# A change to a kernel

A Trainium2 kernel in Tile for eight cores. Each change is traced through the code before it is run; then its result is given, and at the end why.

## The inputs

From the reference program:

~~~python
kernel_name = 'mk_sandwich_d1_jaxref_r4_7fc7d1'
_drawn_inputs = setup_float32
def setup_float32(seed: int=0):
    np.random.seed(seed)
    _w = jnp.asarray
    def _L0_attn_setup():
        import jax, jax.numpy as jnp
        import numpy as np
        B, S, D = (2, 512, 256)
        H = 16
        HD = D // H
        SCALE = HD ** (-0.5)
        key = jax.random.key(0)
        ks = jax.random.split(key, 9)
        init = lambda k, shape: jax.random.normal(k, shape, dtype=jnp.float32) * (1.0 / np.sqrt(shape[-1]))
        return {'x': jax.random.normal(ks[0], (B, S, D), dtype=jnp.float32), 'wq': init(ks[1], (D, D)), 'bq': jnp.zeros((D,), jnp.float32), 'wk': init(ks[2], (D, D)), 'bk': jnp.zeros((D,), jnp.float32), 'wv': init(ks[3], (D, D)), 'bv': jnp.zeros((D,), jnp.float32), 'wo': init(ks[4], (D, D)), 'bo': jnp.zeros((D,), jnp.float32)}
    _L0_attn_in = _L0_attn_setup()
    def _L0_ffn_setup():
        import jax, jax.numpy as jnp
        import numpy as np
        TOP_K = 2
        key = jax.random.key(0)
        ks = jax.random.split(key, 6)
        B, S, D, E = (8, 1024, 256, 8)
        s = 1.0 / np.sqrt(D)
        return {'x': jax.random.normal(ks[0], (B, S, D), dtype=jnp.float32), 'Wr': jax.random.normal(ks[1], (D, E), dtype=jnp.float32) * s, 'br': jnp.zeros((E,), dtype=jnp.float32), 'W1': jax.random.normal(ks[2], (E, D, D), dtype=jnp.float32) * s, 'b1': jnp.zeros((E, D), dtype=jnp.float32), 'W2': jax.random.normal(ks[3], (E, D, D), dtype=jnp.float32) * s, 'b2': jnp.zeros((E, D), dtype=jnp.float32)}
    _L0_ffn_in = _L0_ffn_setup()
    _d = {'L0_attn_x': _L0_attn_in['x'], 'L0_attn_wq': _L0_attn_in['wq'], 'L0_attn_bq': _L0_attn_in['bq'], 'L0_attn_wk': _L0_attn_in['wk'], 'L0_attn_bk': _L0_attn_in['bk'], 'L0_attn_wv': _L0_attn_in['wv'], 'L0_attn_bv': _L0_attn_in['bv'], 'L0_attn_wo': _L0_attn_in['wo'], 'L0_attn_bo': _L0_attn_in['bo'], 'L0_ffn_Wr': _L0_ffn_in['Wr'], 'L0_ffn_br': _L0_ffn_in['br'], 'L0_ffn_W1': _L0_ffn_in['W1'], 'L0_ffn_b1': _L0_ffn_in['b1'], 'L0_ffn_W2': _L0_ffn_in['W2'], 'L0_ffn_b2': _L0_ffn_in['b2']}
    _x0 = _d['L0_attn_x']
    _d['L0_attn_x'] = jax.random.normal(jax.random.fold_in(jax.random.key(0), 1), (4, 2048, 256), dtype=_x0.dtype)
    del _x0
    return _d
def setup_float32(seed=0):
    import zlib
    import numpy as np
    out = dict(_drawn_inputs(seed))
    spreads = {'L0_attn_bq': (0.0, 0.1),
     'L0_attn_bk': (0.0, 0.1),
     'L0_attn_bv': (0.0, 0.1),
     'L0_attn_bo': (0.0, 0.1),
     'L0_ffn_br': (0.0, 0.1),
     'L0_ffn_b1': (0.0, 0.1),
     'L0_ffn_b2': (0.0, 0.1)}
    factors = {}
    for name, (base, spread) in spreads.items():
        noise = np.random.default_rng([zlib.crc32(name.encode()), seed]).standard_normal(out[name].shape)
        drawn = base * np.exp(spread * noise) if base else spread * noise
        out[name] = jnp.asarray(drawn.astype(out[name].dtype))
    for name, factor in factors.items():
        out[name] = (out[name] * factor).astype(out[name].dtype)
    return out
def setup_inputs():
    return {k: jnp.asarray(v).astype(jnp.bfloat16) for k, v in setup_float32(0).items()}
~~~

## The kernel

This version passes the check below.

~~~python
import contextlib
from collections import deque
import ml_dtypes
import numpy as np
import concourse.bass as bass
import concourse.tile as tile
from concourse import mybir
from concourse.masks import make_identity
BF = mybir.dt.bfloat16
F32 = mybir.dt.float32
U32 = mybir.dt.uint32
ACTF = mybir.ActivationFunctionType
ALU = mybir.AluOpType
PSUM = bass.MemoryType.PSUM
ENG = mybir.EngineType
D = 256
H = 16
NU = 8
EPS = 1e-5
SBANKS = 3
SEGMENTS = [[0], [1, 2, 3, 4], [5, 6, 7]]
PHASES = [[0, 1, 2, 3, 4, 5], [6], [7]]
SENDS = [[0, 1, 2, 3, 4, 5], [6, 7]]
BIG = 3.0e38
def input_shard_spec():
    return {"L0_attn_x": (("core_a", "core_b"), None, None)}
def score_tiles():
    tiles, rot = [], 0
    for seg in SEGMENTS:
        streams = []
        for r in range(4):
            pieces = []
            for u in seg:
                for g in range(4):
                    pieces.append((u, 2 * u, 4 * g + r, 128, 0))
                for g in range(4):
                    pieces.append((u, 2 * u + 1, 4 * g + r, 64, 64))
                for j in range(2 * u):
                    for g in range(4):
                        pieces.append((u, j, 4 * g + r, 128, 0))
            banks, cur, used = [], [], 0
            for pc in pieces:
                if used + pc[3] > 512:
                    banks.append(cur)
                    cur, used = [], 0
                cur.append((used, pc))
                used += pc[3]
            banks.append(cur)
            streams.append(banks)
        order = []
        for i in range(max(len(s) for s in streams)):
            for r in range(4):
                if i < len(streams[r]):
                    order.append((r, streams[r][i]))
        tiles += [order[i : i + SBANKS] for i in range(0, len(order), SBANKS)]
    return tiles
def kernel(tc, ins, outs):
    nc = tc.nc
    out = outs[0]
    xs = ins["L0_attn_x"][0]
    with contextlib.ExitStack() as st:
        const = st.enter_context(tc.tile_pool(name="const", bufs=1))
        work = st.enter_context(tc.tile_pool(name="work", bufs=3))
        small = st.enter_context(tc.tile_pool(name="small", bufs=10))
        ppool = st.enter_context(tc.tile_pool(name="ppool", bufs=8))
        ps_s = st.enter_context(tc.tile_pool(name="ps_s", bufs=2, space=PSUM))
        ps_o = st.enter_context(tc.tile_pool(name="ps_o", bufs=1, space=PSUM))
        ps_m = st.enter_context(tc.tile_pool(name="ps_m", bufs=1, space=PSUM))
        st.enter_context(tc.manual_schedule(engines={ENG.PE, ENG.Activation, ENG.DVE, ENG.Pool}))
        xw = [const.tile([128, 2, D], BF, name=f"xw{i}") for i in range(8)]
        def load_x(i):
            src = xs[256 * i : 256 * i + 256, :]
            nc.sync.dma_start(out=xw[i][:], in_=src.rearrange("(j q) d -> q j d", q=128))
        wraw = {nm: const.tile([128, 2, D], BF, name=nm) for nm in ("wq", "wk", "wv", "wo")}
        def load_w(eng, nm):
            eng.dma_start(out=wraw[nm][:], in_=ins[f"L0_attn_{nm}"].rearrange("(k p) n -> p k n", p=128))
        braw = const.tile([1, 2, D], BF, name="braw")
        bv_bc = const.tile([128, D], BF, name="bv_bc")
        bo_bc = const.tile([128, D], BF, name="bo_bc")
        xown = const.tile([128, NU, D], BF, name="xown")
        x0row = const.tile([1, D], BF, name="x0row")
        wr_b = const.tile([128, 2, 8], BF, name="wr_b")
        br_b = const.tile([1, 8], BF, name="br_b")
        maskc = const.tile([128, 64], BF, name="maskc")
        load_w(nc.scalar, "wk")
        load_x(0)
        load_w(nc.sync, "wq")
        nc.gpsimd.dma_start(out=braw[:, 0, :], in_=ins["L0_attn_bq"][None, :])
        nc.gpsimd.dma_start(out=braw[:, 1, :], in_=ins["L0_attn_bk"][None, :])
        load_x(1)
        load_w(nc.sync, "wv")
        nc.sync.dma_start(out=bv_bc[:], in_=ins["L0_attn_bv"][None, :].to_broadcast([128, D]))
        k_ = np.arange(128)[:, None]
        q_ = np.arange(64)[None, :]
        mtab = np.stack([np.where(k_ <= q_, BIG, 0.0), np.where(k_ - 64 <= q_, BIG, 0.0)])
        mtab = nc.inline_tensor(mtab.astype(ml_dtypes.bfloat16), name="mtab")
        p_pe = nc.tensor.partition_id() % 2
        p_sp = nc.sync.partition_id() % 2
        nc.sync.dma_start(out=maskc[:], in_=mtab[bass.ds(p_sp, 1), :, :].rearrange("a p o -> p (a o)"))
        for i in range(2, 8):
            load_x(i)
        for v in range(2):
            src = xs.rearrange("(u s) d -> s u d", s=256)[bass.ds(p_sp * 64 + 128 * v, 64), :, :]
            nc.sync.dma_start(out=xown[64 * v : 64 * v + 64, :, :], in_=src)
        load_w(nc.sync, "wo")
        nc.sync.dma_start(out=bo_bc[:], in_=ins["L0_attn_bo"][None, :].to_broadcast([128, D]))
        nc.sync.dma_start(out=x0row[:], in_=xs[0:1, :])
        nc.sync.dma_start(out=wr_b[:], in_=ins["L0_ffn_Wr"].rearrange("(k p) n -> p k n", p=128))
        nc.sync.dma_start(out=br_b[:], in_=ins["L0_ffn_br"][None, :])
        one1 = const.tile([1, 1], F32, name="one1")
        nc.vector.memset(one1[:], 1.0)
        actw = const.tile([1, 1], F32, name="actw")
        nc.scalar.activation(actw[:], one1[:], ACTF.Exp)
        zer = const.tile([128, 512], BF, name="zer")
        nc.vector.memset(zer[:], 0.0)
        wpad = {nm: const.tile([128, 2, 4, 4, 32], BF, name=nm + "p") for nm in ("wk", "wq")}
        nc.vector.memset(wpad["wk"][:], 0.0)
        nc.vector.memset(wpad["wq"][:], 0.0)
        brow = const.tile([1, 2, 4, 4, 32], BF, name="brow")
        nc.gpsimd.memset(brow[:], 0.0)
        nc.gpsimd.memset(brow[:, 1, :, :, 16:17], 1.0)
        mhalf = const.tile([128, 8], F32, name="mhalf")
        nc.gpsimd.memset(mhalf[:], -0.5)
        one1b = const.tile([1, 1], BF, name="one1b")
        nc.gpsimd.memset(one1b[:], 1.0)
        ident = const.tile([128, 128], BF, name="ident")
        make_identity(nc, ident[:])
        idle = ps_s.tile([128, SBANKS, 512], F32, name="s_ps", tag="s")
        def dummy(n):
            for i in range(n):
                nc.tensor.matmul(idle[:, 0, :], lhsT=zer[:, 0:128], rhs=zer[:], start=True, stop=True)
        dummy(9)
        for i, nm in ((1, "wk"), (0, "wq")):
            for kd in range(2):
                nc.scalar.copy(
                    wpad[nm][:, kd, :, :, 0:16],
                    wraw[nm][:, kd, :].rearrange("p (g h e) -> p g h e", g=4, h=4),
                )
            nc.scalar.copy(
                brow[:, i, :, :, 0:16], braw[:, i, :].rearrange("o (g h e) -> o g h e", g=4, h=4)
            )
        bqk = const.tile([128, 2, 4], F32, name="bqk")
        def bias_cols():
            bps = ps_o.tile([128, 8], F32, name="bps", tag="o")
            for i in range(2):
                for g in range(4):
                    nc.tensor.matmul(
                        bps[:, i * 4 + g : i * 4 + g + 1],
                        lhsT=brow[:, i, g, :, :].rearrange("o h e -> o (h e)"),
                        rhs=one1b[:],
                        start=True,
                        stop=True,
                    )
            nc.vector.tensor_copy(bqk[:].rearrange("p a g -> p (a g)"), bps[:])
        def rstd_of(mv, n, eps=EPS):
            P = mv.shape[0]
            ve = small.tile([P, n], F32, name="ve", tag=f"ve{P}_{n}")
            rs = small.tile([P, n], F32, name="rs", tag=f"rs{P}_{n}")
            nc.gpsimd.tensor_scalar(ve[:], mv[:, :, 1], eps, None, ALU.add)
            nc.gpsimd.tensor_tensor(rs[:], ve[:], mhalf[0:P, 0:n], ALU.pow)
            return rs
        def stats(src_list):
            P = src_list[0].shape[0]
            n = len(src_list)
            mv = small.tile([P, n, 2], F32, name="mv", tag=f"mv{P}_{n}")
            for i, s in enumerate(src_list):
                bs = small.tile([P, 6], F32, name="bs", tag=f"bs{P}")
                nc.vector.bn_stats(bs[:], s)
                nc.vector.bn_aggr(mv[:, i, :], bs[:])
            return mv
        startup = [True, 0]
        def misc(shape, dt, name):
            startup[1] ^= 1
            if startup[0] and not startup[1]:
                return ps_o.tile(shape, dt, name=name, tag="o")
            return ps_m.tile(shape, dt, name=name, tag="m")
        KT = [[const.tile([128, 2, 256], BF, name=f"KT{i}_{a}") for a in range(2)] for i in range(8)]
        QT = [const.tile([128, 4, 128], BF, name=f"QT{i}") for i in range(8)]
        VA = [const.tile([128, 2, H, 32], BF, name=f"VA{i}") for i in range(8)]
        def project(i):
            mv = stats([xw[i][:, 0, :], xw[i][:, 1, :]])
            rs = rstd_of(mv, 2)
            yield 2, 0
            xn = work.tile([128, 2, D], BF, name="xn")
            for t in range(2):
                nc.vector.tensor_scalar(
                    xn[:, t, :], xw[i][:, t, :], mv[:, t, 0:1], rs[:, t : t + 1], ALU.subtract, ALU.mult
                )
            nc.gpsimd.memset(VA[i][:, :, :, 16:32], 1.0)
            yield 1, 1.0
            if i == 0:
                tp = ps_s.tile([128, 2, 256], BF, name="tp0", tag="s")
            else:
                tp = misc([128, 2, 256], BF, "tp")
            for kd in range(2):
                for t in range(2):
                    nc.tensor.transpose(
                        tp[:, kd, t * 128 : t * 128 + 128], xn[:, t, kd * 128 : kd * 128 + 128], ident[:]
                    )
            xT = work.tile([128, 2, 256], BF, name="xT")
            if i == 1:
                nc.scalar.copy(xT[:], tp[:])
            else:
                nc.vector.tensor_copy(xT[:], tp[:])
            own = xT[:].rearrange("p k (t v q) -> p k t v q", t=2, v=2)
            yield 1, 1.1
            def k_mm(kp, g):
                for kd in range(2):
                    nc.tensor.matmul(
                        kp,
                        lhsT=wpad["wk"][:, kd, g, :, :].rearrange("p h e -> p (h e)"),
                        rhs=xT[:, kd, :],
                        start=kd == 0,
                        stop=kd == 1,
                    )
            def q_mm(qp):
                for g in range(4):
                    for kd in range(2):
                        nc.tensor.matmul(
                            qp[:, g, :].rearrange("p (t q) -> p t q", t=2),
                            lhsT=wpad["wq"][:, kd, g, :, :].rearrange("p h e -> p (h e)"),
                            rhs=own[:, kd, :, bass.ds(p_pe, 1), :].rearrange("p t a q -> p t (a q)"),
                            start=kd == 0,
                            stop=kd == 1,
                        )
            def k_evac(kp, gp):
                nc.vector.tensor_tensor(
                    KT[i][gp][:],
                    kp,
                    bqk[:, 1, 2 * gp : 2 * gp + 2].unsqueeze(2).to_broadcast([128, 2, 256]),
                    ALU.add,
                )
            def q_evac(qp):
                nc.vector.tensor_tensor(
                    QT[i][:], qp, bqk[:, 0, :].unsqueeze(2).to_broadcast([128, 4, 128]), ALU.add
                )
            if i == 0:
                s1 = ps_s.tile([128, SBANKS, 512], F32, name="s_ps", tag="s")
                kp = s1[:, 0, :].rearrange("p (b t) -> p b t", b=2)
                k_mm(kp[:, 0, :], 2)
                k_mm(kp[:, 1, :], 3)
                k_evac(kp, 1)
                qp = ps_o.tile([128, 4, 128], F32, name="qp", tag="o")
                q_mm(qp)
                q_evac(qp)
                s2 = ps_s.tile([128, SBANKS, 512], F32, name="s_ps", tag="s")
                for g in range(2):
                    k_mm(s2[:, g, 0:256], g)
                    nc.scalar.activation(
                        KT[i][0][:, g, :],
                        s2[:, g, 0:256],
                        ACTF.Identity,
                        bias=bqk[:, 1, g : g + 1],
                    )
            else:
                qp = misc([128, 4, 128], F32, "qp")
                q_mm(qp[:])
                q_evac(qp[:])
                for gp in range(2):
                    yield 1, 1.2
                    kp = misc([128, 2, 256], F32, "kp")
                    for g2 in range(2):
                        k_mm(kp[:, g2, :], gp * 2 + g2)
                    k_evac(kp[:], gp)
            yield 1, 1.2
            vp = misc([128, 2, 256], F32, "vp")
            for t in range(2):
                for kd in range(2):
                    nc.tensor.matmul(
                        vp[:, t, :],
                        lhsT=xT[:, kd, t * 128 : t * 128 + 128],
                        rhs=wraw["wv"][:, kd, :],
                        start=kd == 0,
                        stop=kd == 1,
                    )
            nc.vector.tensor_tensor(
                VA[i][:, :, :, 0:16],
                vp[:].rearrange("p t (h e) -> p t h e", h=H),
                bv_bc[:].rearrange("p (h e) -> p h e", h=H).unsqueeze(1).to_broadcast([128, 2, H, 16]),
                ALU.add,
            )
        W1 = [const.tile([128, 2, D], BF, name=f"W1_{k}") for k in range(2)]
        W2 = [const.tile([128, 2, D], BF, name=f"W2_{k}") for k in range(2)]
        b1c = const.tile([128, 2, 2], BF, name="b1c")
        b1f = const.tile([128, 2, 2], F32, name="b1f")
        b2r = const.tile([128, 2, D], BF, name="b2r")
        b2s = const.tile([128, D], F32, name="b2s")
        def cols_of(row):
            ps = ps_m.tile([128, 2], F32, name="colp", tag="m")
            for k in range(2):
                nc.tensor.matmul(
                    ps[:, k : k + 1], lhsT=row[:, k * 128 : k * 128 + 128], rhs=one1[:], start=True, stop=True
                )
            c = work.tile([128, 2], F32, name="colc")
            nc.vector.tensor_copy(c[:], ps[:])
            return c
        def row_times(cols, w, n):
            ps = ps_m.tile([1, n], F32, name="rowp", tag="m")
            for k in range(2):
                nc.tensor.matmul(ps[:], lhsT=cols[:, k : k + 1], rhs=w[:, k, :], start=k == 0, stop=k == 1)
            return ps
        def route():
            wv32 = const.tile([128, 2, D], F32, name="wv32")
            wo32 = const.tile([128, 2, D], F32, name="wo32")
            wr32 = const.tile([128, 2, 8], F32, name="wr32")
            nc.gpsimd.tensor_copy(wv32[:], wraw["wv"][:])
            nc.gpsimd.tensor_copy(wo32[:], wraw["wo"][:])
            nc.gpsimd.tensor_copy(wr32[:], wr_b[:])
            mv = stats([x0row[:]])
            rs = rstd_of(mv, 1)
            yield 2, 0
            xn0 = work.tile([1, D], F32, name="lnrow")
            nc.vector.tensor_scalar(xn0[:], x0row[:], mv[:, 0, 0:1], rs[:, 0:1], ALU.subtract, ALU.mult)
            yield 3, 0.7
            c = cols_of(xn0)
            yield 2, 0.7
            v0 = work.tile([1, D], F32, name="v0")
            nc.vector.tensor_tensor(v0[:], row_times(c, wv32, D)[:], bv_bc[0:1, :], ALU.add)
            yield 2, 0.7
            c = cols_of(v0)
            yield 2, 0.7
            y0 = work.tile([1, D], F32, name="y0")
            nc.vector.tensor_tensor(y0[:], row_times(c, wo32, D)[:], bo_bc[0:1, :], ALU.add)
            yield 1, 0
            mv = stats([y0[:]])
            rs = rstd_of(mv, 1)
            yield 2, 0
            l0 = work.tile([1, D], F32, name="lnrow")
            nc.vector.tensor_scalar(l0[:], y0[:], mv[:, 0, 0:1], rs[:, 0:1], ALU.subtract, ALU.mult)
            x1 = work.tile([1, D], F32, name="x10")
            nc.vector.tensor_tensor(x1[:], l0[:], x0row[:], ALU.add)
            mv = stats([x1[:]])
            rs = rstd_of(mv, 1)
            yield 2, 0
            l1 = work.tile([1, D], F32, name="lnrow")
            nc.vector.tensor_scalar(l1[:], x1[:], mv[:, 0, 0:1], rs[:, 0:1], ALU.subtract, ALU.mult)
            yield 3, 0.7
            c = cols_of(l1)
            yield 2, 0.7
            sc = work.tile([1, 8], F32, name="sc")
            nc.vector.tensor_tensor(sc[:], row_times(c, wr32, 8)[:], br_b[:], ALU.add)
            mx = work.tile([1, 8], F32, name="mx")
            ix = const.tile([1, 8], U32, name="ix")
            nc.vector.max_with_indices(mx[:], ix[:], sc[:])
            for k in range(2):
                e = nc.values_load(ix[0:1, k : k + 1], engines=[ENG.SP], min_val=0, max_val=7)
                nc.sync.dma_start(
                    out=W1[k][:],
                    in_=ins["L0_ffn_W1"][bass.ds(e, 1), :, :].rearrange("a (k p) n -> p (a k) n", p=128),
                )
                nc.sync.dma_start(
                    out=W2[k][:],
                    in_=ins["L0_ffn_W2"][bass.ds(e, 1), :, :].rearrange("a (k p) n -> p (a k) n", p=128),
                )
                nc.sync.dma_start(
                    out=b1c[:, k, :],
                    in_=ins["L0_ffn_b1"][bass.ds(e, 1), :].rearrange("a (k p) -> p (a k)", p=128),
                    allow_slow_non_contiguous=True,
                )
                nc.sync.dma_start(
                    out=b2r[:, k, :], in_=ins["L0_ffn_b2"][bass.ds(e, 1), :].to_broadcast([128, D])
                )
            yield 5, 0
            nc.gpsimd.tensor_copy(b1f[:], b1c[:])
            nc.gpsimd.tensor_tensor(b2s[:], b2r[:, 0, :], b2r[:, 1, :], ALU.add)
        tiles = score_tiles()
        nt = len(tiles)
        onat = [const.tile([128, D], BF, name=f"onat{u}") for u in range(NU)]
        npieces = [sum(1 for tl in tiles for _, b in tl for _, pc in b if pc[0] == u) for u in range(NU)]
        need_pair = [max(pc[0] for _, b in tl for _, pc in b) for tl in tiles]
        pe_cols = [0]
        def emit_qk(t, fill=0):
            ps = ps_s.tile([128, SBANKS, 512], F32, name="s_ps", tag="s")
            while fill > 0:
                w = min(fill, 512)
                nc.tensor.matmul(ps[:, 0, 0:w], lhsT=zer[:, 0:128], rhs=zer[:, 0:w], start=True, stop=True)
                fill -= w
            n = max(len(b) for _, b in tiles[t])
            for s in range(n):
                for bi, (r, bank) in enumerate(tiles[t]):
                    if s < len(bank):
                        off, (u, j, h, w, q0) = bank[s]
                        g = h // 4
                        nc.tensor.matmul(
                            ps[:, bi, off : off + w],
                            lhsT=KT[j // 2][g // 2][32 * r : 32 * r + 32, g % 2, (j % 2) * 128 : (j % 2) * 128 + 128],
                            rhs=QT[u][32 * r : 32 * r + 32, g, q0 : q0 + w],
                            start=True,
                            stop=True,
                        )
            return ps
        def emit_exp(t, ps):
            pt = ppool.tile([128, SBANKS, 512], BF, name="pt")
            fills = [sum(pc[3] for _, pc in bank) for _, bank in tiles[t]]
            if all(f == fills[0] for f in fills):
                nb, f = len(fills), fills[0]
                nc.scalar.activation(pt[:, 0:nb, 0:f], ps[:, 0:nb, 0:f], ACTF.Exp, scale=0.25)
            else:
                for bi, f in enumerate(fills):
                    nc.scalar.activation(pt[:, bi, 0:f], ps[:, bi, 0:f], ACTF.Exp, scale=0.25)
            return pt
        def emit_mask(t, pt):
            runs = []
            for bi, (r, bank) in enumerate(tiles[t]):
                mine_, i = [], 0
                while i < len(bank):
                    off, (u, j, h, w, q0) = bank[i]
                    n = 1
                    while i + n < len(bank) and bank[i + n][1][3] == w and bank[i + n][1][1] == j:
                        n += 1
                    if j >= 2 * u:
                        mine_.append((off, n, w))
                    i += n
                runs.append(mine_)
            if all(x == runs[0] for x in runs):
                todo = [(0, len(runs), x) for x in runs[0]]
            else:
                todo = [(bi, 1, x) for bi, xs_ in enumerate(runs) for x in xs_]
            for bi, nb, (off, n, w) in todo:
                v = pt[:, bi : bi + nb, off : off + n * w].rearrange("p b (n w) -> p b n w", w=w)[:, :, :, 0:64]
                m = maskc[:].unsqueeze(1).unsqueeze(1).to_broadcast([128, nb, n, 64])
                nc.vector.tensor_tensor(v, v, m, ALU.min)
        oacc = {}
        done = [0] * NU
        avq = deque()
        def emit_av(upto, limit=10000):
            if avq and avq[0][0] <= upto:
                cur = min(e[4][0] for e in avq)
                todo = [e for e in avq if e[0] <= upto and e[4][0] == cur][:limit]
                todo.sort(key=lambda e: -e[4][3])
                pe_cols[0] += 32 * len(todo)
                for e in todo:
                    avq.remove(e)
                    t, pt, bi, off, (u, j, h, w, q0) = e
                    if u not in oacc:
                        oacc[u] = ps_o.tile([128, H, 32], F32, name="oacc", tag="o")
                    nc.tensor.matmul(
                        oacc[u][q0 : q0 + w, h, :],
                        lhsT=pt[:, bi, off : off + w],
                        rhs=VA[j // 2][:, j % 2, h, :],
                        start=done[u] == 0,
                        stop=done[u] == npieces[u] - 1,
                        skip_group_check=True,
                    )
                    done[u] += 1
                if done[cur] < npieces[cur]:
                    return None
                return cur
            return None
        def normalise(u):
            rc = work.tile([128, H], F32, name="rc")
            nc.vector.reciprocal(rc[:], oacc[u][:, :, 16])
            nc.vector.tensor_tensor(
                onat[u][:].rearrange("p (h e) -> p h e", h=H),
                oacc[u][:, :, 0:16],
                rc[:].unsqueeze(2).to_broadcast([128, H, 16]),
                ALU.mult,
            )
        x1 = [const.tile([128, D], F32, name=f"x1_{u}") for u in range(NU)]
        phase_of = {u: (i, ph.index(u)) for i, ph in enumerate(PHASES) for u in ph}
        hin = [const.tile([128, 2, 128 * len(ph)], BF, name=f"hin{i}") for i, ph in enumerate(PHASES)]
        def transpose2(src, dst):
            tp = ps_m.tile([128, 2, 128], BF, name="tp2", tag="m")
            for k in range(2):
                nc.tensor.transpose(tp[:, k, :], src[:, k * 128 : k * 128 + 128], ident[:])
            nc.vector.tensor_copy(dst, tp[:])
        def post_attn(u):
            oT = work.tile([128, 2, 128], BF, name="oT")
            transpose2(onat[u], oT[:])
            yield 1, 0.9
            ap = ps_m.tile([128, D], F32, name="ap", tag="m")
            for k in range(2):
                nc.tensor.matmul(ap[:], lhsT=oT[:, k, :], rhs=wraw["wo"][:, k, :], start=k == 0, stop=k == 1)
            z = work.tile([128, D], F32, name="z")
            nc.vector.tensor_tensor(z[:], ap[:], bo_bc[:], ALU.add)
            mv = stats([z[:]])
            rs = rstd_of(mv, 1)
            yield 2, 0
            zn = work.tile([128, D], F32, name="zn")
            nc.vector.tensor_scalar(zn[:], z[:], mv[:, 0, 0:1], rs[:, 0:1], ALU.subtract, ALU.mult)
            nc.vector.tensor_tensor(x1[u][:], zn[:], xown[:, u, :], ALU.add)
            mv2 = stats([x1[u][:]])
            rs2 = rstd_of(mv2, 1)
            yield 2, 0
            xn1 = work.tile([128, D], BF, name="xn1")
            nc.vector.tensor_scalar(xn1[:], x1[u][:], mv2[:, 0, 0:1], rs2[:, 0:1], ALU.subtract, ALU.mult)
            yield 2, 0.8
            i, ui = phase_of[u]
            transpose2(xn1, hin[i][:, :, ui * 128 : ui * 128 + 128])
        every = [const.tile([128, 8, len(ph), D], BF, name=f"ev{i}") for i, ph in enumerate(SENDS)]
        mine = [const.tile([128, len(ph), D], BF, name=f"mine{i}") for i, ph in enumerate(SENDS)]
        send_of = {u: (i, ph.index(u)) for i, ph in enumerate(SENDS) for u in ph}
        hT = [const.tile([128, 4, 128 * len(ph)], BF, name=f"hT{i}") for i, ph in enumerate(PHASES)]
        def ffn_up(i):
            nc.scalar.activation(actw[:], one1[:], ACTF.Gelu)
            n = 128 * len(PHASES[i])
            per = min(4, (SBANKS * 512) // n)
            for m0 in range(0, 4, per):
                s = ps_s.tile([128, SBANKS, 512], F32, name="s_ps", tag="s")
                flat = s[:].rearrange("p a b -> p (a b)")
                for km in range(m0, m0 + per):
                    k, m = km // 2, km % 2
                    c = 0
                    while c < n:
                        pos = (km - m0) * n + c
                        w = min(n - c, 512 - pos % 512)
                        for kd in range(2):
                            nc.tensor.matmul(
                                flat[:, pos : pos + w],
                                lhsT=W1[k][:, kd, m * 128 : m * 128 + 128],
                                rhs=hin[i][:, kd, c : c + w],
                                start=kd == 0,
                                stop=kd == 1,
                            )
                        c += w
                for km in range(m0, m0 + per):
                    k, m = km // 2, km % 2
                    pos = (km - m0) * n
                    nc.scalar.activation(
                        hT[i][:, km, :], flat[:, pos : pos + n], ACTF.Gelu, bias=b1f[:, k, m : m + 1]
                    )
        def ffn_down(i):
            last = i == len(PHASES) - 1
            def apply(z, mv, rs, u):
                si, ui = send_of[u]
                zn = work.tile([128, D], F32, name="zn")
                nc.vector.tensor_scalar(zn[:], z[:], mv[:, 0, 0:1], rs[:, 0:1], ALU.subtract, ALU.mult)
                (nc.vector if last else nc.gpsimd).tensor_tensor(mine[si][:, ui, :], zn[:], x1[u][:], ALU.add)
            prev = None
            for ui, u in enumerate(PHASES[i]):
                fp = ps_m.tile([128, D], F32, name="fp", tag="m")
                for km in range(4):
                    nc.tensor.matmul(
                        fp[:],
                        lhsT=hT[i][:, km, ui * 128 : ui * 128 + 128],
                        rhs=W2[km // 2][:, km % 2, :],
                        start=km == 0,
                        stop=km == 3,
                    )
                z = work.tile([128, D], F32, name="z")
                nc.vector.tensor_tensor(z[:], fp[:], b2s[:], ALU.add)
                if prev:
                    apply(*prev)
                mv = stats([z[:]])
                prev = (z, mv, rstd_of(mv, 1, eps=4 * EPS), u)
                yield 1, (1.0 if ui + 1 < len(PHASES[i]) else 0)
            apply(*prev)
        outv = out.rearrange("b (u v p i) d -> p v i b u d", u=8, v=2, p=2)
        def gather(i):
            ph = SENDS[i]
            u0, nu = ph[0], len(ph)
            with tc.collective(
                replica_groups=[list(range(8))], shared_outs=[every[i][:]], sems=1
            ) as cc:
                (recv,) = cc.sems
                inc = cc.remote_dma_broadcast_einops(
                    every[i][:].rearrange("p r u d -> p r (u d)"),
                    mine[i][:].rearrange("p u d -> p (u d)"),
                    remote_sem=recv,
                    repeat="R p f -> S p R f",
                )
                cc.wait_inc(recv, inc, acquire=[every[i][:]])
            src = every[i][:].rearrange("p (b a) u d -> a p b u d", a=2)
            for v in range(2):
                for a in range(2):
                    o, f = outv[a, v, :, :, u0 : u0 + nu, :], src[a, 64 * v : 64 * v + 64]
                    if nu <= 4:
                        for k in range(nu):
                            (nc.scalar if a else nc.sync).dma_start(out=o[:, :, k, :], in_=f[:, :, k, :])
                    else:
                        for b in range(4):
                            nc.sync.dma_start(out=o[:, b], in_=f[:, b])
        p0, p1 = project(0), project(1)
        next(p0)
        next(p1)
        next(p0)
        next(p1)
        dummy(2)
        next(p0)
        next(p1)
        bias_cols()
        next(p0)
        next(p1)
        scores, pts = {}, {}
        def issue_exp(t):
            pts[t] = emit_exp(t, scores.pop(t))
            for bi, (r, bank) in enumerate(tiles[t]):
                for off, pc in bank:
                    avq.append((t, pts[t], bi, off, pc))
        scores[0] = emit_qk(0)
        issue_exp(0)
        next(p1)
        next(p1)
        p2 = project(2)
        next(p2)
        LAG = 3
        misc_free = [0.0]
        class Side:
            def __init__(self, task, at, cost, prio, kind):
                self.task, self.at, self.cost, self.prio, self.kind = task, at, cost, prio, kind
                self.steps = 0
            def step(self, t):
                self.steps += 1
                pe_cols[0] += int(900 * self.cost - 300) if self.cost else 0
                if self.cost:
                    misc_free[0] = max(misc_free[0], t) + self.cost
                try:
                    gap, self.cost = next(self.task)
                    self.at = t + gap
                    return True
                except StopIteration:
                    return False
        side = [Side(project(i) if i > 2 else p2, 1 if i == 2 else LAG, 0, 0.1 * i, ("pair", i)) for i in range(2, 8)]
        side[0].steps = 1
        side.insert(0, Side(p0, 0, 1.2, 0, ("pair", 0)))
        side.insert(1, Side(p1, 0, 1.2, 0, ("pair", 1)))
        side[0].steps = side[1].steps = 6
        pair2 = side[2]
        side.append(Side(route(), 20, 0, 1.5, ("route",)))
        phase_done = {i: 0 for i in range(len(PHASES))}
        up_next = 0
        def finished(e, t):
            side.remove(e)
            if e.kind[0] == "post":
                phase_done[phase_of[e.kind[1]][0]] += 1
            elif e.kind[0] == "down":
                gather(e.kind[1])
        def force(pair, steps, t):
            for e in list(side):
                if e.kind[0] == "pair" and e.kind[1] <= pair:
                    while e.steps < steps:
                        if not e.step(t):
                            finished(e, t)
                            break
                    misc_free[0] = min(misc_free[0], t + 1)
        t, ended = 0, None
        while t < nt:
            if 1 <= t <= nt:
                emit_mask(t - 1, pts[t - 1])
            if t + 1 < nt:
                force(need_pair[t + 1], 6, t)
                want = 1280 - 384 - pe_cols[0]
                scores[t + 1] = emit_qk(t + 1, 128 * max(0, -(-want // 128)) if t > 2 else 0)
                pe_cols[0] = 0
            if t == LAG:
                startup[0] = False
            if 0 <= t - LAG < nt:
                force(need_pair[t - LAG], 99, t)
            if ended is not None:
                normalise(ended)
                side.append(Side(post_attn(ended), max(t + 1, 38), 0.8, 2 if ended < 7 else 1, ("post", ended)))
                ended = None
            else:
                ended = emit_av(t - LAG, 18)
            active = [e for e in side if e.kind[0] == "pair"][: 3 if t < LAG else 2] + [e for e in side if e.kind[0] != "pair"]
            if t == 1:
                pair2.step(t)
                pair2.at = t
            ran_misc = 0
            for e in sorted(active, key=lambda e: (e.cost == 0, e.prio)):
                if e.at > t:
                    continue
                if e.cost and (ran_misc >= 2 if t < LAG else ran_misc or misc_free[0] > t + 0.3):
                    continue
                ran_misc += e.cost > 0
                if not e.step(t):
                    finished(e, t)
            if t + 1 < nt:
                issue_exp(t + 1)
            if up_next < len(PHASES) and phase_done[up_next] == len(PHASES[up_next]):
                if up_next == 0 and not any(e.kind[0] == "route" for e in side):
                    ffn_up(up_next)
                    side.append(Side(ffn_down(up_next), t + 1, 1.0, 1, ("down", up_next)))
                    up_next += 1
            t += 1
        emit_mask(nt - 1, pts[nt - 1])
        if ended is not None:
            normalise(ended)
            side.append(Side(post_attn(ended), nt, 0.8, 2, ("post", ended)))
        while True:
            ended = emit_av(nt)
            if ended is None:
                continue
            normalise(ended)
            if ended == NU - 1:
                break
            side.append(Side(post_attn(ended), nt, 0.8, 2, ("post", ended)))
        for e in list(side):
            while e.step(nt):
                pass
            finished(e, nt)
        post, down6, down7 = post_attn(NU - 1), ffn_down(1), ffn_down(2)
        next(post)
        next(post)
        ffn_up(1)
        next(post)
        next(down6)
        next(post)
        for _ in post:
            pass
        for _ in down6:
            pass
        ffn_up(2)
        for _ in down7:
            pass
        gather(1)
~~~

## The check

Each version is built for the chip and then run in the instruction-level simulator with its race detector on. The run must end, and the outputs must be finite and agree with the reference within bounds. A version can fail by a data race, a semaphore race, a deadlock, NaN or inf, wrong values, a read of memory that it has not written, or a refusal by the build. The simulator fills memory that was never written with NaN and refuses most reads of bytes that still belong to an earlier tile. Tile gives a tile its slot at its first write; tiles of one tag take their slots in the order in which the code first writes them, while other ready work may be reordered; a deadlock over slots is found when the kernel is built. The race detector takes semaphore waits and drains, with what follows from them, as order. Queue order serves between TensorE's matmuls and transposes, except in the row-tile case below; on another engine it does not order a compute instruction's write after an earlier compute instruction's read, whatever the distance. It also counts as data races, when nothing orders them, two engines on one PSUM bank and 32-partition quadrant, reads included; two matmuls from different row tiles of one tiling mode into one bank and quadrant; and two Pool instructions in which different Q7 cores both read or both write the same 16 partitions, the cores being counted from each operand's start partition. A wait on an engine's compute instruction covers its earlier compute instructions. Most reads of SBUF or PSUM bytes last written under another tensor's name are refused, padding included.

## Change 1, to the kernel above

~~~diff
--- before.py
+++ after.py
@@ -9,8 +9,10 @@
 BF = mybir.dt.bfloat16
 F32 = mybir.dt.float32
 U32 = mybir.dt.uint32
+I32 = mybir.dt.int32
 ACTF = mybir.ActivationFunctionType
 ALU = mybir.AluOpType
+AX = mybir.AxisListType
 PSUM = bass.MemoryType.PSUM
 ENG = mybir.EngineType
 D = 256
@@ -22,6 +24,7 @@
 PHASES = [[0, 1, 2, 3, 4, 5], [6], [7]]
 SENDS = [[0, 1, 2, 3, 4, 5], [6, 7]]
 BIG = 3.0e38
+SAFE = 280.0
 def input_shard_spec():
     return {"L0_attn_x": (("core_a", "core_b"), None, None)}
 def score_tiles():
@@ -62,6 +65,7 @@
         const = st.enter_context(tc.tile_pool(name="const", bufs=1))
         work = st.enter_context(tc.tile_pool(name="work", bufs=3))
         small = st.enter_context(tc.tile_pool(name="small", bufs=10))
+        tmp = st.enter_context(tc.tile_pool(name="tmp", bufs=1))
         ppool = st.enter_context(tc.tile_pool(name="ppool", bufs=8))
         ps_s = st.enter_context(tc.tile_pool(name="ps_s", bufs=2, space=PSUM))
         ps_o = st.enter_context(tc.tile_pool(name="ps_o", bufs=1, space=PSUM))
@@ -94,6 +98,10 @@
         q_ = np.arange(64)[None, :]
         mtab = np.stack([np.where(k_ <= q_, BIG, 0.0), np.where(k_ - 64 <= q_, BIG, 0.0)])
         mtab = nc.inline_tensor(mtab.astype(ml_dtypes.bfloat16), name="mtab")
+        c_ = np.arange(256)[None, :]
+        ftab = np.stack([np.where(c_ <= 128 * (k_ // 64) + 64 * p + k_ % 64, 0.0, -BIG) for p in range(2)])
+        ftab = nc.inline_tensor(ftab.astype(ml_dtypes.bfloat16), name="ftab")
+        fmask = const.tile([128, 256], BF, name="fmask")
         p_pe = nc.tensor.partition_id() % 2
         p_sp = nc.sync.partition_id() % 2
         nc.sync.dma_start(out=maskc[:], in_=mtab[bass.ds(p_sp, 1), :, :].rearrange("a p o -> p (a o)"))
@@ -102,6 +110,7 @@
         for v in range(2):
             src = xs.rearrange("(u s) d -> s u d", s=256)[bass.ds(p_sp * 64 + 128 * v, 64), :, :]
             nc.sync.dma_start(out=xown[64 * v : 64 * v + 64, :, :], in_=src)
+        nc.sync.dma_start(out=fmask[:], in_=ftab[bass.ds(p_sp, 1), :, :].rearrange("a p o -> p (a o)"))
         load_w(nc.sync, "wo")
         nc.sync.dma_start(out=bo_bc[:], in_=ins["L0_attn_bo"][None, :].to_broadcast([128, D]))
         nc.sync.dma_start(out=x0row[:], in_=xs[0:1, :])
@@ -116,6 +125,8 @@
         wpad = {nm: const.tile([128, 2, 4, 4, 32], BF, name=nm + "p") for nm in ("wk", "wq")}
         nc.vector.memset(wpad["wk"][:], 0.0)
         nc.vector.memset(wpad["wq"][:], 0.0)
+        ones16 = const.tile([H, 1], F32, name="ones16")
+        nc.gpsimd.memset(ones16[:], 1.0)
         brow = const.tile([1, 2, 4, 4, 32], BF, name="brow")
         nc.gpsimd.memset(brow[:], 0.0)
         nc.gpsimd.memset(brow[:, 1, :, :, 16:17], 1.0)
@@ -177,6 +188,11 @@
         KT = [[const.tile([128, 2, 256], BF, name=f"KT{i}_{a}") for a in range(2)] for i in range(8)]
         QT = [const.tile([128, 4, 128], BF, name=f"QT{i}") for i in range(8)]
         VA = [const.tile([128, 2, H, 32], BF, name=f"VA{i}") for i in range(8)]
+        norms = const.tile([128, 8, 3, 4, 4], F32, name="norms")
+        sel = const.tile([128, 4], BF, name="sel")
+        nc.vector.memset(sel[:], 0.0)
+        for r in range(4):
+            nc.vector.memset(sel[32 * r : 32 * r + 16, r : r + 1], 1.0)
         def project(i):
             mv = stats([xw[i][:, 0, :], xw[i][:, 1, :]])
             rs = rstd_of(mv, 2)
@@ -279,6 +295,17 @@
                 bv_bc[:].rearrange("p (h e) -> p h e", h=H).unsqueeze(1).to_broadcast([128, 2, H, 16]),
                 ALU.add,
             )
+            sqk = tmp.tile([128, 4, 256], BF, name="sqk")
+            for gp in range(2):
+                nc.vector.tensor_tensor(sqk[:, 2 * gp : 2 * gp + 2, :], KT[i][gp][:], KT[i][gp][:], ALU.mult)
+            sqq = tmp.tile([128, 4, 128], BF, name="sqq")
+            nc.gpsimd.tensor_tensor(sqq[:], QT[i][:], QT[i][:], ALU.mult)
+            yield 2, 0.6
+            np_ = misc([128, 3, 4, 4], F32, "np")
+            for a, sq in enumerate((sqk[:, :, 0:128], sqk[:, :, 128:256], sqq[:])):
+                for g in range(4):
+                    nc.tensor.matmul(np_[:, a, g, :], lhsT=sq[:, g, :], rhs=sel[:], start=True, stop=True)
+            nc.vector.tensor_copy(norms[:, i], np_[:])
         W1 = [const.tile([128, 2, D], BF, name=f"W1_{k}") for k in range(2)]
         W2 = [const.tile([128, 2, D], BF, name=f"W2_{k}") for k in range(2)]
         b1c = const.tile([128, 2, 2], BF, name="b1c")
@@ -389,8 +416,9 @@
                             stop=True,
                         )
             return ps
-        def emit_exp(t, ps):
-            pt = ppool.tile([128, SBANKS, 512], BF, name="pt")
+        def emit_exp(t, ps, pt=None):
+            if pt is None:
+                pt = ppool.tile([128, SBANKS, 512], BF, name="pt")
             fills = [sum(pc[3] for _, pc in bank) for _, bank in tiles[t]]
             if all(f == fills[0] for f in fills):
                 nb, f = len(fills), fills[0]
@@ -423,14 +451,16 @@
         oacc = {}
         done = [0] * NU
         avq = deque()
-        def emit_av(upto, limit=10000):
-            if avq and avq[0][0] <= upto:
-                cur = min(e[4][0] for e in avq)
-                todo = [e for e in avq if e[0] <= upto and e[4][0] == cur][:limit]
+        redo_q = deque()
+        def emit_av(upto, limit=10000, queue=None):
+            queue = avq if queue is None else queue
+            if queue and queue[0][0] <= upto:
+                cur = min(e[4][0] for e in queue)
+                todo = [e for e in queue if e[0] <= upto and e[4][0] == cur][:limit]
                 todo.sort(key=lambda e: -e[4][3])
                 pe_cols[0] += 32 * len(todo)
                 for e in todo:
-                    avq.remove(e)
+                    queue.remove(e)
                     t, pt, bi, off, (u, j, h, w, q0) = e
                     if u not in oacc:
                         oacc[u] = ps_o.tile([128, H, 32], F32, name="oacc", tag="o")
@@ -456,6 +486,98 @@
                 rc[:].unsqueeze(2).to_broadcast([128, H, 16]),
                 ALU.mult,
             )
+        def oversize():
+            mk = tmp.tile([128, 2, 4, 4], F32, name="mk")
+            mk2 = tmp.tile([128, 2, H], BF, name="mk2")
+            for a in range(2):
+                nc.vector.tensor_reduce(
+                    mk[:, a], norms[:, :, a].rearrange("p i g r -> p g r i"), AX.X, ALU.max
+                )
+            nc.vector.tensor_tensor(
+                mk2[:, 0, :].rearrange("p (g r) -> p g r", g=4), mk[:, 0], mk[:, 1], ALU.max
+            )
+            nc.vector.tensor_reduce(
+                mk2[:, 1, :].rearrange("p (g r) -> p g r", g=4),
+                norms[:, :, 2].rearrange("p i g r -> p g r i"),
+                AX.X,
+                ALU.max,
+            )
+            tp = ps_m.tile([H, 2, 128], BF, name="tpn", tag="m")
+            for a in range(2):
+                nc.tensor.transpose(tp[:, a, :], mk2[:, a, :], ident[:])
+            mx = work.tile([H, 2], F32, name="mxn")
+            nc.vector.tensor_reduce(mx[:], tp[:], AX.X, ALU.max)
+            over = work.tile([H, 1], F32, name="over")
+            nc.vector.tensor_tensor(over[:], mx[:, 0:1], mx[:, 1:2], ALU.mult)
+            nc.vector.tensor_scalar(over[:], over[:], SAFE * SAFE, None, ALU.is_gt)
+            cnt = ps_m.tile([1, 1], F32, name="cnt", tag="m")
+            nc.tensor.matmul(cnt[:], lhsT=over[:], rhs=ones16[:], start=True, stop=True)
+            cnti = const.tile([1, 1], I32, name="cnti")
+            nc.vector.tensor_copy(cnti[:], cnt[:])
+            return nc.values_load(
+                cnti[0:1, 0:1], engines=[ENG.PE, ENG.Activation, ENG.DVE], min_val=0, max_val=H
+            )
+        def shift_by_max(u):
+            mx = work.tile([128, 4, 4], F32, name="rowmax")
+            for h in range(H):
+                g, r = h // 4, h % 4
+                parts = work.tile([128, 4], F32, name="rowpart")
+                n = 0
+                for i0 in range(0, u, 6):
+                    k = min(6, u - i0)
+                    s = ps_s.tile([128, SBANKS, 512], F32, name="s_ps", tag="s")
+                    flat = s[:].rearrange("p a b -> p (a b)")
+                    for i in range(i0, i0 + k):
+                        nc.tensor.matmul(
+                            flat[:, 256 * (i - i0) : 256 * (i - i0) + 256],
+                            lhsT=QT[u][32 * r : 32 * r + 32, g, :],
+                            rhs=KT[i][g // 2][32 * r : 32 * r + 32, g % 2, :],
+                            start=True,
+                            stop=True,
+                        )
+                    nc.vector.tensor_reduce(parts[:, n : n + 1], flat[:, 0 : 256 * k], AX.X, ALU.max)
+                    n += 1
+                s = ps_s.tile([128, SBANKS, 512], F32, name="s_ps", tag="s")
+                nc.tensor.matmul(
+                    s[:, 0, 0:256],
+                    lhsT=QT[u][32 * r : 32 * r + 32, g, :],
+                    rhs=KT[u][g // 2][32 * r : 32 * r + 32, g % 2, :],
+                    start=True,
+                    stop=True,
+                )
+                sm = tmp.tile([128, 256], F32, name="smask")
+                nc.vector.tensor_tensor(sm[:], s[:, 0, 0:256], fmask[:], ALU.add)
+                nc.vector.tensor_reduce(parts[:, n : n + 1], sm[:], AX.X, ALU.max)
+                nc.vector.tensor_reduce(mx[:, g, r : r + 1], parts[:, 0 : n + 1], AX.X, ALU.max)
+            spread = tmp.tile([128, 4, 4, 32], BF, name="spread")
+            nc.vector.memset(spread[:], 0.0)
+            nc.vector.tensor_scalar(spread[:, :, :, 16], mx[:], -1.0, None, ALU.mult)
+            tp = ps_m.tile([128, 4, 128], BF, name="tpx", tag="m")
+            for g in range(4):
+                nc.tensor.transpose(tp[:, g, :], spread[:, g].rearrange("p r e -> p (r e)"), ident[:])
+            nc.vector.tensor_tensor(QT[u][:], QT[u][:], tp[:], ALU.add)
+        def redo(flying):
+            kept = dict(oacc), list(done)
+            oacc.clear()
+            done[:] = [0] * NU
+            for u in range(NU):
+                shift_by_max(u)
+            for t in range(flying[0]):
+                pt = emit_exp(t, emit_qk(t))
+                emit_mask(t, pt)
+                for bi, (r, bank) in enumerate(tiles[t]):
+                    for off, pc in bank:
+                        redo_q.append((t, pt, bi, off, pc))
+                while redo_q:
+                    ended = emit_av(t, queue=redo_q)
+                    if ended is not None:
+                        normalise(ended)
+            for t in flying:
+                emit_exp(t, emit_qk(t), pts[t])
+                emit_mask(t, pts[t])
+            oacc.clear()
+            oacc.update(kept[0])
+            done[:] = kept[1]
         x1 = [const.tile([128, D], F32, name=f"x1_{u}") for u in range(NU)]
         phase_of = {u: (i, ph.index(u)) for i, ph in enumerate(PHASES) for u in ph}
         hin = [const.tile([128, 2, 128 * len(ph)], BF, name=f"hin{i}") for i, ph in enumerate(PHASES)]
@@ -633,10 +755,21 @@
                             finished(e, t)
                             break
                     misc_free[0] = min(misc_free[0], t + 1)
+        first_flying = min(t for t, u in enumerate(need_pair) if u > SEGMENTS[-2][-1])
+        checked = None
         t, ended = 0, None
         while t < nt:
-            if 1 <= t <= nt:
+            if t >= 1:
                 emit_mask(t - 1, pts[t - 1])
+            skip_av = ended is not None
+            if ended is not None:
+                normalise(ended)
+                if ended == SEGMENTS[-2][-1]:
+                    force(NU - 1, 99, t)
+                    with tc.If(oversize() > 0):
+                        redo(range(first_flying, t + 1))
+                    checked = t
+                side.append(Side(post_attn(ended), t + 1, 0.8, 2 if ended < 7 else 1, ("post", ended)))
             if t + 1 < nt:
                 force(need_pair[t + 1], 6, t)
                 want = 1280 - 384 - pe_cols[0]
@@ -645,14 +778,11 @@
             if t == LAG:
                 startup[0] = False
             if 0 <= t - LAG < nt:
-                force(need_pair[t - LAG], 99, t)
-            if ended is not None:
-                normalise(ended)
-                side.append(Side(post_attn(ended), max(t + 1, 38), 0.8, 2 if ended < 7 else 1, ("post", ended)))
-                ended = None
-            else:
-                ended = emit_av(t - LAG, 18)
-            active = [e for e in side if e.kind[0] == "pair"][: 3 if t < LAG else 2] + [e for e in side if e.kind[0] != "pair"]
+                force(need_pair[t - LAG], 7, t)
+            ended = None if skip_av else emit_av(t - LAG, 18)
+            active = [e for e in side if e.kind[0] == "pair"][: 3 if t < LAG else 2] + [
+                e for e in side if e.kind[0] == "route" or e.kind[0] != "pair" and checked is not None
+            ]
             if t == 1:
                 pair2.step(t)
                 pair2.at = t
~~~

### Trace

1. The hunks, in order.
 - Constants: I32, AX, `SAFE`.
 - Pool `tmp`, `bufs=1`, in SBUF.
 - `ftab`, an inline tensor, and `fmask` [128,256], loaded by an SP DMA.
 - `ones16` [16,1], Pool memset.
 - `norms` [128,8,3,4,4] F32; `sel` [128,4], DVE memsets.
 - `project` tail: `sqk` and `sqq` in `tmp`, a new `yield 2, 0.6`, then 12 matmuls into `np_` (tag "o" or "m") and a copy to `norms`.
 - `emit_exp` takes a given `pt`; `emit_av` takes a queue.
 - `oversize`, `shift_by_max`, `redo`: new code using tags "m", "s", "o" and `pt`.
 - Main loop: normalise moved earlier, `tc.If`, `force(...,7)`, post-attention steps held until `checked`.

2. Constants. `ones16`, `sel` and `fmask` are each fully written before use, and the two-row `ftab` is indexed by `p_sp` in 0..1. The 64-row halves in `ftab` match query order `128*(k//64)+64*p+k%64`. These close.

3. Step counts of `project(i)`, i≥1. Yields: after stats (1), after xn (2), after xT (3), q with the first gp yield (4), k0 (5), k1 (6), vp plus VA plus squares up to the new yield (7), norms (8, ends). So `force(...,7)` suffices for VA, and `force(NU-1, 99, t)` completes norms before `oversize`. For p0, `steps = 6` is set after its four nexts and its next step is likewise vp/VA/squares, then norms. This closes.

4. Does `sqk`, one slot, survive two interleaved projections? `sqk = tmp.tile(...)` is first written on DVE in step 7. Its last readers are the `np_` matmuls of step 8. The slot frees only after step 8 of the same pair.
 - At t=0 the active pairs are p0, p1, p2 (`3 if t < LAG`). p0 and p1 have `at` 0 and cost 1.2; p2 has `at` 1. `ran_misc >= 2 if t < LAG` lets two run. p0 takes step 7 and gets `at = 2`. p1 takes step 7 and gets `at = 2`.
 - So DVE order holds p0's sqk writes, p1's VA add, then p1's sqk writes. The latter need p0's sqk released, hence p0's `np_` matmuls on PE.
 - At t=1: `emit_mask(0)`, `force(need_pair[2], 6)` with need_pair 0 (tiles 0..2 are segment 0), which does nothing since p0 has more than 6 steps. `force(..., 7)` needs t≥3. `pair2.step(t)` issues p2's `xn` on DVE, behind p1's sqk writes. Then `pair2.at = t`, so p2 with cost 1.0 runs in the loop while p0 and p1 stay at 2. That step issues on PE `nc.tensor.transpose(tp..., xn...)`.
 - At t=2 p0 finally takes step 8, issuing the `np_` matmuls on PE after those transposes.

5. Does anything open this ring? PE: p2's transposes wait for p2's xn on DVE. DVE: xn stands behind p1's sqk write. That write waits for the slot, which p0's `np_` matmuls free, and these stand behind p2's transposes on PE. `tc.manual_schedule(engines={PE, Activation, DVE, Pool})` covers both engines, so code order is the emitted order there. The Trainium skill gives VectorE strict FIFO and says TensorE reorders only weight loads, with matmuls in program order. `sqq` has the same single slot, from Pool. The ring is closed: four waits, with no outside event able to break it.

6. `oacc` inside `redo`. Tag "o" has one bank: `ps_s` takes 2×3 banks, `ps_o` 1, `ps_m` 1, eight in all. Segment [1..4] streams: u=1 has 4×128, 4×64, then 8×128 columns, 1792 in all, or 3.5 banks. Bank 3 of each r holds two pieces of u=1 and two of u=2. In tile order positions 12..15 are bank 3 of r0..r3, so local tile 4 (t=7) holds r0..r2 and tile 5 (t=8) holds r3. Does `redo` allocate oacc[2] too early?
 - In the main loop `cur = min(e[4][0] for e in queue)` also sees later tiles already in `avq`, so u=1 stays current until its r3 pieces are consumed.
 - In `redo`, `redo_q` holds only tile t, and `while redo_q` drains it. After u=1's pieces of tile 7, cur becomes 2 and `ps_o.tile(..., tag="o")` is first written while oacc[1] still needs tile 8's matmuls and its normalise. Those matmuls come later on PE. This is a second slot cycle, also visible when the kernel is built, whether or not the branch is taken.

7. Flying tiles. Segments give 3, 35 and 55 tiles, so nt=93 and `first_flying` = 38. u=4 can finish no earlier than t=40, as tile 37 needs t-3≥37; the If then comes at about t=41 with tiles 38..41 live. Four of eight `pt` slots remain for `redo`, and `scores[t+1]` is not yet emitted, so `ps_s` is free. This closes.

8. Operands. `mk2` is BF, [128,16] transposes into [16,2,128] BF, matching its input dtype. `cnt` is an F32 product from PSUM converted by DVE to I32. Pool is used only on SBUF (`sqq`). DVE adds in `shift_by_max` take one PSUM input each (`s` or `tp`). `values_load` names PE, Activation and DVE, the engines that `redo` uses. In each score tile of `shift_by_max` one r is used, so row tiles do not mix in a bank concurrently; the next use of the slot waits for the DVE read. No refusal appears.

9. Values. Adding minus the row maximum through the row-16 slot works because `brow[:, 1, :, :, 16:17]` puts 1.0 there in KT; squares through `sel` cover only the 16 real rows. These would give sensible numbers if reached.

10. Weighing. Step 5 is a ring that holds on every schedule keeping engine order, already in the first three turns. Step 6 is a second, independent one. Both are slot waits that the build should find before any run, ahead of any race or value question. The forecast is a deadlock over slots.

Verdict before the run: it deadlocks (chance of passing: 5 in 100).

### Result

The version deadlocked.

~~~text
concourse.bass_interp.DeadlockException: Deadlock detected!
Tile sqq_442 (needed by I-443, InstTensorTensor from kernel.py::302) is waiting for a slot of tag 'sqq' (without tag= or offset=, a tile's tag is its name) of pool 'tmp' (bufs=1); all of that tag's slots are held by sqq_431.
Tile sqk_439 (needed by I-440, InstTensorTensor from kernel.py::300) is waiting for a slot of tag 'sqk' (without tag= or offset=, a tile's tag is its name) of pool 'tmp' (bufs=1); all of that tag's slots are held by sqk_428.
If the tiles on a line above must be live at the same time, raise bufs= for their tag or give some of them another tag.
Core 0, ins I-441, InstTensorTensor from kernel.py::300 deadlocked waiting for instruction I-440, InstTensorTensor from kernel.py::300 to start in instruction I-441
Core 0, ins I-448, InstTensorTensor from kernel.py::450 deadlocked waiting for instruction I-441, InstTensorTensor from kernel.py::300 to start in instruction I-448
Core 0, ins I-459, InstTensorScalarPtr from kernel.py::202 deadlocked waiting for instruction I-448, InstTensorTensor from kernel.py::450 to start in instruction I-459
Core 0, ins I-460, InstTensorScalarPtr from kernel.py::202 deadlocked waiting for instruction I-459, InstTensorScalarPtr from kernel.py::202 to start in instruction I-460
Core 0, ins I-461, InstMemset from kernel.py::205 deadlocked waiting for instruction I-443, InstTensorTensor from kernel.py::302 to start in instruction I-461
Core 0, ins I-463, InstMatmult from kernel.py::213 deadlocked waiting for instruction I-459, InstTensorScalarPtr from kernel.py::202 to complete in instruction I-463
Core 0, ins I-464, InstMatmult from kernel.py::213 deadlocked waiting for instruction I-460, InstTensorScalarPtr from kernel.py::202 to complete in instruction I-464
Core 0, ins I-464, InstMatmult from kernel.py::213 deadlocked waiting for instruction I-463, InstMatmult from kernel.py::213 to start in instruction I-464
[cut]
~~~

## Trying a fix

Steps 4 and 5 found it: sqk_439 (I-440) waits for sqk_428, and I-459 queues behind it; transpose I-463 waits for I-459. sqq_442 waits for sqq_431 alike. Squares and their matmuls can share one step. Step 6's cycle over tag "o" in redo is mended too.

~~~diff
--- before.py
+++ after.py
@@ -296,4 +296,5 @@
                 ALU.add,
             )
+            yield 2, 0.6
             sqk = tmp.tile([128, 4, 256], BF, name="sqk")
             for gp in range(2):
@@ -301,5 +302,4 @@
             sqq = tmp.tile([128, 4, 128], BF, name="sqq")
             nc.gpsimd.tensor_tensor(sqq[:], QT[i][:], QT[i][:], ALU.mult)
-            yield 2, 0.6
             np_ = misc([128, 3, 4, 4], F32, "np")
             for a, sq in enumerate((sqk[:, :, 0:128], sqk[:, :, 128:256], sqq[:])):
@@ -570,4 +570,7 @@
                         redo_q.append((t, pt, bi, off, pc))
                 while redo_q:
+                    cur = min(e[4][0] for e in redo_q)
+                    if any(done[v] < npieces[v] for v in range(cur)):
+                        break
                     ended = emit_av(t, queue=redo_q)
                     if ended is not None:
~~~

Each `sqk` and `sqq` is now written and read within one step, so a slot's last reader always precedes its next writer in code order, with no added space. In `redo` a unit starts only when the lower ones are complete; at most two of its `pt` tiles wait beside four flying ones, within eight slots. The step counts stay. The unproven part is the If, never reached so far, with its register loads and joins. Chance of passing: 72 in 100.

The patched version passed the check.

The run passed, so the ring over `sqk` and `sqq` is gone and no other fault stopped it. The patched version was not run on a chip. The patch cures the fault. It gives up the two-turn gap in which other work could run between the squares and their `np_` matmuls. Two slots for each of the two tags would be another place to mend, so the squares and their matmuls need not share one step in every cure. The `redo` hunk was not run alone, so no run shows its need; that rests on step 6.

## Why change 1 failed

The rule, from the message: a tile's first write waits until its tag's slot is free, and `tmp` has `bufs=1`. With `manual_schedule`, code order holds on PE, DVE and Pool. A one-slot tile whose last reader is emitted after a `yield` therefore fails once another projection claims the tag in between and the reader's queue comes to depend on that claim.

Before the change, `project` carried SBUF tiles such as `xn` over a `yield` in `work`, with `bufs=3`. Its PSUM tiles of tags "o" and "m" were written and read within one step.

On a chip. The build stops while the instructions are being ordered, so no program exists and nothing reaches a chip.

The trace in hindsight. Steps 4 and 5 decided it. Step 5's count of four waits holds; the message only adds the mask, which stands between the squares and `xn` in DVE's order. Step 6's second fault, tag "o" claimed for the next unit inside `while redo_q`, is guarded in the patched version, whose loop breaks while a lower unit is incomplete; no run tested it alone. Step 10's expectation that the build finds the ring is settled. Step 8's finding of no refusal is supported by the patched version, which keeps those lines. Step 9's values are not settled by it: the shift runs only if `oversize()` is above 0, and nothing printed shows that the passing run took that arm.

To carry over. When a new tile is written before a generator's `yield` and read after it, interleave by hand one more instance than its tag has slots: two for a tag with one slot. Check whether work emitted between them on the writer's and reader's queues closes a ring through the slot.
